# A change to a kernel

A Trainium2 kernel in raw Bass. Each change is traced through the code before it is run; then its result is given, and at the end why.

## The kernel

This version passes the check below. Parts that the changes do not touch are left out, as marked.

~~~python
from contextlib import ExitStack
import numpy as np
import concourse.bass as bass
from concourse import mybir
F32 = mybir.dt.float32
F32R = mybir.dt.float32r
BF16 = mybir.dt.bfloat16
I32 = mybir.dt.int32
U16 = mybir.dt.uint16
ACT = mybir.ActivationFunctionType
ALU = mybir.AluOpType
AX = mybir.AxisListType
P = 128
B, S, D = 8, 128, 128
# ... lines 15 to 22 left out
def spin(k, pe, bank, n):
    for _ in range(n):
# ... lines 25 to 27 left out
        self.sem, self.total = sem, 0
    def take(self, count):
        base = self.total
        self.total += count
        return Share(self.sem, base)
class Share:
    def __init__(self, sem, base):
        self.sem, self.base = sem, base
# ... lines 36 to 39 left out
        self.eng, self.sem, self.base, self.n = eng, sem, 0, 0
# ... lines 41 to 132 left out
class Attention:
    STEPS = 2 * B
    def __init__(self, k, norm, turn, kind, setup=None, behind=None):
        self.k, self.norm, self.turn, self.kind = k, norm, turn, kind
        self.setup, self.behind = setup, behind
        self.H = 8 if kind == "context" else 16
        self.dh = D // self.H
# ... lines 140 to 143 left out
        self.v = k.ctx.rearrange("t (b n) -> t b n", b=B)[:, :, P:CTX] if kind == "context" else k.v_tok if self.proj else k.xn
# ... lines 145 to 170 left out
    def tensor(self, pe, tail=None):
# ... lines 172 to 190 left out
        for s in range(self.STEPS + 4):
# ... lines 192 to 217 left out
            if tail is not None and s >= self.STEPS - 2:
                tail(pe, s - self.STEPS)
# ... lines 220 to 349 left out
    def vector(self, dve, after, tail=None):
# ... lines 351 to 367 left out
        for s in range(self.STEPS + (5 if self.kind == "packed" else late)):
# ... lines 369 to 377 left out
            if tail is not None and s >= self.STEPS:
                tail(dve, s - self.STEPS)
# ... lines 380 to 465 left out
    def pool(self, pool, after, first, then=None):
# ... lines 467 to 551 left out
    def scalar(self, act, tail=None):
# ... lines 553 to 560 left out
        for s in range(2, self.STEPS + 4):
# ... lines 562 to 569 left out
                if s <= self.STEPS + 1:
                    self.outputs(act, (s - 3) // 2)
                if self.proj and s >= 5:
                    self.outputs_turned(act, (s - 5) // 2)
            if tail is not None and s >= self.STEPS - 1:
                tail(act, s - self.STEPS)
    def values(self, act, h):
        k = self.k
        bank = (OB, MB)[h] if self.kind == "packed" else 2 + h
        act.wait_ge(*self.vp_done.upto(h + 1))
        act.activation(k.v_tok[:, 4 * h:4 * h + 4, :], k.ps[:, bank, :].rearrange("t (b n) -> t b n", b=4), ACT.Copy)\
            .then_inc(self.v_ready.sem, 1)
    def queries(self, act, h):
        k = self.k
        act.wait_ge(*self.qk_done.upto(2 * h + 1))
        act.activation(k.q_all[:, h * HALF:(h + 1) * HALF], k.ps[:, 0 if h else 2, :], ACT.Copy, scale=Q_SCALE)\
            .then_inc(self.q_ready.sem, 1)
    def weights(self, act, s):
        k = self.k
        i = s % 2
        act.wait_ge(*self.max_ready.upto(s + 1))
        if s >= 2:
            act.wait_ge(*self.pt_done.upto(s - 1))
        for j in range(self.hp):
            at = j % self.per * P
            e = act.activation(k.pair[i][:, j, 0:self.T], k.ps[:, 2 * i + j // self.per, at:at + self.T], ACT.Exp,
                               bias=k.nmx[i][:, j:j + 1])
        e.then_inc(self.p_ready.sem, 1)
    def outputs(self, act, b):
        k = self.k
        act.wait_ge(*self.av_done.upto(2 * b + 2))
        if b:
            act.wait_ge(*self.back_done.upto(b))
        act.activation(k.o_aug, k.ps[:, OB, 0:2 * P], ACT.Copy).then_inc(self.o_ready.sem, 1)
    def outputs_turned(self, act, b):
        k = self.k
        act.wait_ge(*self.ot_done.upto(b + 1))
        if b:
            act.wait_ge(*self.y_done.upto(b))
        act.activation(k.oT, k.ps[:, MB, 2 * P:3 * P], ACT.Copy).then_inc(self.oT_ready.sem, 1)
class Experts:
    def __init__(self, k, norm, turn, kind):
        self.k, self.norm, self.turn, self.kind = k, norm, turn, kind
        self.nf = 2 if kind == "bit" else 4
        self.func = {"gelu": ACT.Gelu, "bit": ACT.Silu}.get(kind, ACT.Relu)
        self.routed = kind != "dense"
        self.b2 = kind in ("relu", "gelu", "gate")
        if kind == "dense":
            self.order = [(1, 0), (1, 1)]
        else:
            first = ["shared", 0, 1] if kind == "bit" else [0, 1]
            split = 3 if kind == "bit" else 6
            self.order = [(e, h) for h in range(2) for e in first] + [(e, h) for e in range(2, split) for h in range(2)] + \
                [(e, h) for h in range(2) for e in range(split, 8)]
        self.items = len(self.order)
        self.last = [max(n for n, it in enumerate(self.order) if it[1] == h) for h in range(2)]
        self.second_at = {"bit": 2, "dense": 0, "gelu": 1, "gate": 1}.get(kind, 0)
        sig = k.sig
        self.h_done = sig["ff_h_done"].take(self.items * self.nf)
        self.h_ready = sig["ff_h_ready"].take(self.items * self.nf)
        self.singles = 4 if kind == "gate" else 1
        self.o_done = sig["ff_o_done"].take(self.items + self.singles - 1)
        self.acc_done = sig["ff_acc_done"].take(self.items + self.singles - 1)
        self.x_split = sig["ff_x_split"].take(2)
        self.x_high, self.x_low = k.bit_x_parts if kind == "bit" else k.x_parts
        if self.routed:
            self.router_done = sig["ff_router_done"].take(2)
        if kind != "bit":
            self.w1_loaded, self.w2_loaded, self.w1_split = [], [], []
            for p in range(2):
                n = 4 if self.routed else p
                self.w1_loaded.append(k.w1_loaded[p].take(16 * n))
                self.w2_loaded.append(k.w2_loaded[p].take(16 * n))
                self.w1_split.append(sig[f"ff_w1_split{p}"].take(n))
        if self.b2:
            self.w_ready = sig["ff_w_ready"].take(1)
            self.w_turned = sig["ff_w_turned"].take(1)
            self.wT_ready = sig["ff_wT_ready"].take(1)
            self.b2_done = sig["ff_b2_done"].take(1)
        if kind in ("gelu", "gate", "bit"):
# ... lines 650 to 655 stand in the diff
    def last_of(self, e):
        return max(self.index(e, h) for h in range(2))
    def sync(self, sp, w1, w2, before=()):
        for other in before:
            sp.wait_ge(*other.o_done.upto(other.items))
        if self.kind == "dense":
            self.load_w1(sp, w1, 1)
            self.load_w2(sp, w2, 1)
            return
        for e in range(2):
            self.load_w1(sp, w1[e], e)
            self.load_w2(sp, w2[e], e)
        for e in range(2, 8):
            sp.wait_ge(*self.w1_split[e % 2].upto(e // 2))
            self.load_w1(sp, w1[e], e)
            sp.wait_ge(*self.o_done.upto(self.last_of(e - 2) + 1))
            self.load_w2(sp, w2[e], e)
# ... lines 673 to 679 stand in the diff
            self.route_logits(pe, 0)
        self.layer1(pe, 0)
        if beside is not None:
            beside(pe, -1)
        for n in range(self.items):
            if n == self.second_at:
                self.turn.tensor_half(pe, 1)
                if self.kind == "bit":
                    spin(k, pe, 2, 5)
                    self.route_logits(pe, 1)
                elif self.routed:
                    self.route_logits(pe, 0)
                if self.kind == "gate":
                    spin(k, pe, PT0 + 1, 4)
                if self.kind == "gelu":
                    self.route_logits(pe, 1)
            if self.kind == "dense":
                self.layer2(pe, n)
            if n + 1 < self.items:
                self.layer1(pe, n + 1)
                if n == self.second_at and self.kind in ("relu", "gate"):
                    self.route_logits(pe, 1)
            elif tail is not None:
                tail(pe)
            if beside is not None:
                beside(pe, n)
            if self.kind != "dense":
                self.layer2(pe, n)
            if self.b2 and n == 2:
                self.turn_weights(pe)
            if self.b2 and n == 3:
                self.biases(pe)
    def route_logits(self, pe, h):
        k = self.k
        R = {"gelu": 12}.get(self.kind, 8)
        bank = 6 + h if self.kind == "bit" else 6
        pe.wait_ge(*self.turn.xT_ready.upto(h + 1))
        for t in range(4 * h, 4 * h + 4):
            m = pe.matmul(k.ps[:, bank, 16 * t:16 * t + R], k.xnT[:, t * P:(t + 1) * P], k.router[self.kind],
                          start=True, stop=True)
        m.then_inc(self.router_done.sem, 1)
    def turn_weights(self, pe):
        k = self.k
        pe.wait_ge(*self.w_ready.upto(1))
        pe.transpose(k.ps[0:64, 7, 0:P], k.w[:, :], k.ident).then_inc(self.w_turned.sem, 1)
    def biases(self, pe):
        k = self.k
        pe.wait_ge(*self.wT_ready.upto(1))
        k.arrived(pe, "b2")
        for h in range(2):
            m = pe.matmul(k.ps[:, 6 + h, :], k.wT_small, k.b2_blocks[self.kind][:, h * HALF:(h + 1) * HALF],
                          start=True, stop=True)
        m.then_inc(self.b2_done.sem, 1)
    def layer1(self, pe, n):
        k = self.k
        e, h = self.order[n]
        pe.wait_ge(*self.x_split.upto(h + 1))
        if self.kind == "bit":
            at = 0 if e == "shared" else (e + 1) * 256
            signs = k.bit_w1T[:, at:at + 256]
            parts = [(signs, self.x_high), (signs, self.x_low)]
        else:
            p = e % 2
            pe.wait_ge(*self.w1_split[p].upto(e // 2 + 1))
            parts = [(k.w1_high[p], self.x_high), (k.w1_low[p], self.x_high), (k.w1_high[p], self.x_low)]
        for c in range(self.nf):
            if n:
                pe.wait_ge(*self.h_ready.upto(self.nf * (n - 1) + c + 1))
            for j, (w, x) in enumerate(parts):
                m = pe.matmul(k.ps[:, c, :], w[:, c * P:(c + 1) * P], x[:, h * HALF:(h + 1) * HALF],
                              start=j == 0, stop=j == len(parts) - 1)
            m.then_inc(self.h_done.sem, 1)
    def layer2(self, pe, n):
        k = self.k
        e, h = self.order[n]
        if n >= 2:
            pe.wait_ge(*self.acc_done.upto(n - 1))
        if self.kind == "dense":
            pe.wait_ge(*self.turn.xT_ready.upto(h + 1))
            self.residual(pe, n, 0)
        pe.wait_ge(*self.h_ready.upto(self.nf * (n + 1)))
        if self.kind == "bit":
# ... lines 762 to 768 stand in the diff
                self.residual(pe, n, j)
            for c in range(self.nf):
                m = pe.matmul(k.ps[:, self.bank(n, j), j * P:(j + 1) * P], k.hT[n % 2][:, c, j * P:(j + 1) * P], w2[c],
                              start=c == 0 and self.kind != "dense", stop=c == self.nf - 1)
            if j == 3 or n == self.items - 1 and self.singles == 4:
                m.then_inc(self.o_done.sem, 1)
    def residual(self, pe, n, j):
        k = self.k
        at = self.order[n][1] * HALF + j * P
        pe.matmul(k.ps[:, 4 + n % 2, j * P:(j + 1) * P], k.xnT[:, at:at + P], k.ident, start=True, stop=False)
    def scalar(self, act, rates=None, beside=None):
        k = self.k
        for n in range(self.items):
            if n == self.second_at + 1:
                self.turn.scalar_half(act, 1)
                if self.kind == "bit":
                    self.exponentials(act, 0, k.logit[:, 0:4, :])
                if self.kind == "gelu":
                    self.exponentials(act, 0, k.lang)
            if n == 3 and self.kind == "gelu":
                self.exponentials(act, 1, k.logit)
                rates(act)
            self.hidden(act, n)
            if beside is not None:
                beside(act, n)
            if n == 4 and self.kind == "bit":
                self.exponentials(act, 1, k.logit[:, 4:8, :])
            if n == 2 and self.kind == "gate":
                self.exponentials(act, 0, k.logit)
            if self.b2 and n == 3:
                act.wait_ge(*self.w_turned.upto(1))
                act.activation(k.wT_small, k.ps[0:64, 7, 0:P], ACT.Copy).then_inc(self.wT_ready.sem, 1)
    def exponentials(self, act, r, arg):
        act.wait_ge(*self.l_ready.upto(r + 1))
        act.activation(arg[:, :, :], arg[:, :, :], ACT.Exp, scale=-1.0 if self.kind == "gate" else 1.0)\
            .then_inc(self.e_ready.sem, 1)
    def hidden(self, act, n):
        k = self.k
        e, h = self.order[n]
        if n >= 2:
            act.wait_ge(*self.o_done.upto(n - 1))
        for c in range(self.nf):
            act.wait_ge(*self.h_done.upto(self.nf * n + c + 1))
            bias, scale = 0.0, 1.0
            if self.kind == "bit":
                j = c if e == "shared" else 2 * e + 2 + c
                scale = k.bit_scale[:, j:j + 1]
            else:
                j = k.col[self.kind + "_b1"] + c + (4 * e if self.routed else 0)
                bias = k.cols[:, j:j + 1]
            act.activation(k.hT[n % 2][:, c, :], k.ps[:, c, :], self.func, bias=bias, scale=scale)\
                .then_inc(self.h_ready.sem, 1)
    def vector_start(self, dve, split_first=True):
        if split_first:
            self.split_x(dve, 0)
        self.norm.normal(dve, 1)
        if self.kind == "bit":
            self.bit_ranks(dve, 0)
        self.split_x(dve, 1)
        if self.kind == "bit":
            self.add(dve, 0, self.k.x)
            self.bit_gates(dve, 0)
        elif self.routed:
            self.route(dve)
    def split_x(self, dve, h):
        dve.wait_ge(*self.turn.xT_ready.upto(h + 1))
        self.split(dve, self.k.dchain, self.k.xnT, self.x_high, self.x_low, h * HALF).then_inc(self.x_split.sem, 1)
    def vector(self, dve, after=None, done=None, last=None):
        k, c = self.k, self.k.dchain
        splits = {}
        if self.b2:
            splits = {self.last_of(e - 2) - 1: e for e in range(2, 8)}
        for n in range(self.items):
            if n == 3 and self.kind == "bit":
                self.bit_ranks(dve, 1)
            if n or self.kind != "bit":
                self.add(dve, n, k.x)
            if n == 3 and self.kind == "bit":
                self.bit_gates(dve, 1)
            if n in splits:
# ... lines 849 to 851 left out
            if self.b2 and n == 3:
                dve.wait_ge(*self.b2_done.upto(1))
                dve.wait_ge(*self.acc_done.upto(4))
                for h in range(2):
                    c.link(dve.tensor_tensor(k.x[:, 4 * h:4 * h + 4, :], k.x[:, 4 * h:4 * h + 4, :],
                                             k.ps[:, 6 + h, :].rearrange("s (b d) -> s b d", d=D), ALU.add))
# ... lines 858 to 879 left out
    def add(self, dve, n, acc):
# ... lines 881 to 885 left out
        if self.kind == "dense":
            ins = dve.tensor_tensor(acc[:, 4 * h:4 * h + 4, :], bcast(k.dense_b2, 1, 4),
                                    k.ps[:, 4 + n % 2, :].rearrange("s (b d) -> s b d", d=D), ALU.add)
        elif e == "shared":
            ins = dve.tensor_tensor(acc[:, 4 * h:4 * h + 4, :], acc[:, 4 * h:4 * h + 4, :],
                                    k.ps[:, 4 + n % 2, :].rearrange("s (b d) -> s b d", d=D), ALU.add)
# ... lines 892 to 903 left out
    def route(self, dve):
# ... lines 905 to 912 left out
        if self.kind == "gate":
# ... lines 914 to 920 left out
        if self.kind == "gelu":
# ... lines 922 to 942 left out
        if self.kind == "relu":
# ... lines 944 to 979 left out
class Depool:
# ... lines 981 to 1001 left out
    def add(self, dve, h):
        k = self.k
        dve.wait_ge(*self.y_done.upto(h + 1))
        k.dchain.link(dve.tensor_tensor(k.x[:, 4 * h:4 * h + 4, :], k.x[:, 4 * h:4 * h + 4, :],
                                        k.ps[:, self.banks[h], :].rearrange("s (b d) -> s b d", d=D), ALU.add))
# ... lines 1007 to 1039 left out
class Mamba:
# ... lines 1041 to 1247 left out
    def gates(self, act, h):
        k = self.k
        for c in range(2):
            act.wait_ge(*self.in_done.upto(2 * h + c + 1))
            act.activation(k.gate[:, c, h * HALF:(h + 1) * HALF], k.ps[:, 6 - 2 * c + h, :], ACT.Silu)                .then_inc(self.gate_ready.sem, 1)
# ... lines 1253 to 1277 left out
    def vector(self, dve, after):
# ... lines 1279 to 1305 left out
        for h in range(2):
            dve.wait_ge(*self.out_done.upto(h + 1))
            c_.link(dve.tensor_tensor(k.x[:, 4 * h:4 * h + 4, :], k.x[:, 4 * h:4 * h + 4, :],
                                      k.ps[:, h, :].rearrange("s (b d) -> s b d", d=D), ALU.add))
# ... lines 1310 to 1327 left out
    def gated(self, dve):
# ... lines 1329 to 1333 left out
        for b in range(B):
# ... lines 1335 to 1337 left out
            t = dve.scalar_tensor_tensor(k.yg[:, 1, at], k.ps[:, 4 + b // 4, b % 4 * P:(b % 4 + 1) * P],
                                         k.s_last[:, 1, b:b + 1], k.gate[:, 1, at], ALU.add, ALU.mult)
            if b % 4 == 3:
                t.then_inc(self.yg_ready.sem, 1)
    def pool(self, pool):
# ... lines 1343 to 1348 left out
        for s in range(self.steps):
# ... lines 1350 to 1363 left out
            if s == self.N + 6:
                pool.wait_ge(*self.gate_ready.upto(4))
                k.pchain.settle()
                pool.tensor_tensor(k.yg[:, 0, :], k.yg[:, 0, :], k.gate[:, 0, :], ALU.mult).then_inc(self.yg_ready.sem, 1)
class WideCross:
# ... lines 1369 to 1394 left out
    def sync(self, sp, null_v):
        k = self.k
        sp.wait_ge(*self.turn.xT_ready.upto(2))
        sp.dma_start(k.wv[M:M + 1, :].rearrange("o (h d) -> o h d", h=self.H), bcast(null_v, 1, self.H))\
# ... lines 1399 to 1639 left out
COL = {name: sum(n for _, n in ROWS[:j]) for j, (name, _) in enumerate(ROWS)}
NROWS = sum(n for _, n in ROWS)
WIDE = ["ln1_g", "ln1_b", "ln2_g", "ln2_b", "dense_b2", "b_in0", "b_in3", "g_init0", "g_init3", "ln_scale", "ln_bias"]
LOADS = {"x": 1, "x_late": 1, "first": 1, "l0": 6, "lens": 1, "rows": len(ROWS), "routers": 3, "gates": 3, "pool_consts": 1,
         "masks": 1, "ctx": 1, "keys": 6, "wide": len(WIDE) + 4, "b2": 24, "bit": 11, "l3": 2, "mamba": 6, "null_k": 2,
# ... lines 1645 to 1664 left out
class Setup:
# ... lines 1666 to 1736 left out
    def vector_context(self, dve, part):
        k, c = self.k, self.k.dchain
        if part < 2:
            k.arrived(dve, "ctx")
            for b in range(4 * part, 4 * part + 4):
                c.step(dve.bn_stats(k.bn[0:M, b, :], k.ctx[0:M, b * CTX:(b + 1) * CTX]))
# ... lines 1743 to 1796 left out
    def pool_counts(self, pool):
# ... lines 1798 to 1801 left out
        pool.tensor_tensor(k.ctx_n[0:M, :, :], k.ctx[0:M, :].rearrange("p (b c) -> p b c", c=CTX)[:, :, 0:D],
                           bcast(k.ctx_ms[0:M, :], 2, D), ALU.mult).then_inc(self.ctxn_ready.sem, 1)
# ... lines 1804 to 1816 left out
    def tensor_raw(self, pe):
# ... lines 1818 to 1820 left out
        for b in range(B):
            m = pe.matmul(k.ps[:, b // 4, b % 4 * P:(b % 4 + 1) * P], k.pickT[0:M, b * P:(b + 1) * P],
                          k.patches[0:M, b * D:(b + 1) * D], start=b % 4 == 0, stop=True, skip_group_check=True)
            if b % 4 == 3:
                m.then_inc(self.pooled_done.sem, 1)
    def tensor_context(self, pe, h):
        k = self.k
        if h == 0:
            k.arrived(pe, "ctx")
            pe.wait_ge(*self.raw_ready.upto(2))
        for b in range(4 * h, 4 * h + 4):
            for c in range(2):
# ... lines 1833 to 1835 left out
                t = pe.transpose(k.ps[:, j // 4 % 2, j % 4 * P:j % 4 * P + M],
                                 k.ctx[0:M, b * CTX + c * P:b * CTX + (c + 1) * P], k.ident[0:M, 0:M])
# ... lines 1838 to 1907 left out
        self.rounded = t("rounded", 1)
        self.turned = t("turned", 9)
        self.in_sbuf = t("in_sbuf", 9)
    def vector(self, dve):
        k, c = self.k, self.k.dchain
        k.arrived(dve, "bit")
        for j, (raw, n, width) in enumerate(((k.bit_raw1, 18, P), (k.bit_raw2, 9, 2 * P))):
            sc = k.bit_scale[:, 18 * j:18 * j + n]
            c.link(dve.tensor_reduce(sc, raw[:, :, :], AX.X, ALU.add, apply_absolute_value=True))
            c.link(dve.tensor_scalar(sc, sc, 1.0 / width, 1e-5, ALU.mult, ALU.max))
        c.step(dve.tensor_scalar(k.bit_half[:, :], k.bit_scale[:, :], 0.5, None, ALU.mult))
        dve.tensor_scalar(k.bit_mhalf[:, :], k.bit_scale[:, :], -0.5, None, ALU.mult).then_inc(self.scale_ready.sem, 1)
    def pool(self, pool):
        k, c = self.k, self.k.pchain
        pool.wait_ge(*self.scale_ready.upto(1))
        for j, (raw, n, width) in enumerate(((k.bit_raw1, 18, P), (k.bit_raw2, 9, 2 * P))):
            for t in range(n):
                q = slice(18 * j + t, 18 * j + t + 1)
                scale, times = (k.bit_scale[:, q], ALU.mult) if j else (1.0, ALU.mult)
                c.step(pool.tensor_scalar(k.bit_up[:, 0:width], raw[:, t, :], k.bit_half[:, q], scale, ALU.is_gt, times))
                c.link(pool.tensor_scalar(k.bit_down[:, 0:width], raw[:, t, :], k.bit_mhalf[:, q], scale, ALU.is_lt, times))
                last = pool.tensor_tensor(raw[:, t, :], k.bit_up[:, 0:width], k.bit_down[:, 0:width], ALU.subtract)
                if j == 1 and t == n - 1:
                    last.then_inc(self.rounded.sem, 1)
                else:
                    c.link(last)
    def tensor(self, pe):
        k = self.k
        pe.wait_ge(*self.rounded.upto(1))
        for e in range(9):
            if e >= 2:
                pe.wait_ge(*self.in_sbuf.upto(e - 1))
            for c in range(2):
                pe.transpose(k.ps[:, e % 2, c * P:(c + 1) * P], k.bit_raw1[:, 2 * e + c, :], k.ident)
            for c in range(2):
                t = pe.transpose(k.ps[:, e % 2, (2 + c) * P:(3 + c) * P], k.bit_raw2[:, e, c * P:(c + 1) * P], k.ident)
            t.then_inc(self.turned.sem, 1)
    def scalar(self, act):
        k = self.k
        for e in range(9):
            act.wait_ge(*self.turned.upto(e + 1))
            act.activation(k.bit_w1T[:, e * 256:(e + 1) * 256], k.ps[:, e % 2, 0:256], ACT.Copy)
            act.activation(k.bit_w2T[:, e * 256:(e + 1) * 256], k.ps[:, e % 2, 256:512], ACT.Copy)\
                .then_inc(self.in_sbuf.sem, 1)
class Arena:
    def __init__(self, tensor):
        self.tensor, self.at, self.most = tensor, 0, 0
    def take(self, *shape, dtype=F32):
        n = int(np.prod(shape))
        words = n if dtype == F32 else (n + 1) // 2
        v = self.tensor[:, self.at:self.at + words]
        if dtype == BF16:
            v = v.bitcast(BF16)
        self.at += (words + 7) // 8 * 8
        self.most = max(self.most, self.at)
        assert self.at <= self.tensor.shape[1], (self.at, self.tensor.shape)
        if len(shape) == 2:
            v = v.rearrange("p (a b) -> p a b", a=shape[0])
        elif len(shape) == 3:
            v = v.rearrange("p (a b c) -> p a b c", a=shape[0], b=shape[1])
        return v
    def rewind(self, at):
        self.at = at
class Kit:
    def arrived(self, eng, group):
        eng.wait_ge(self.loads[group], 16 * LOADS[group])
SIGNALS = """at_vb_ready at_vp_done at_qk_done at_turned_qk at_q_ready wc_clear var_ready rstd_ready
xn_ready x_turned xnT_ready at_kv_ready at_v_ready
at_clear sa_s_done sa_max_ready sa_p_ready sa_pt_done sa_pT_ready sa_av_done sa_o_ready
sa_back_done sa_on_ready sa_res_done sa_ot_done sa_y_done at_oT_ready ff_h_done ff_h_ready ff_o_done ff_acc_done
ff_router_done ff_w_ready ff_w_turned ff_wT_ready ff_b2_done ff_l_ready ff_e_ready ff_x_split ff_w1_split0
ff_w1_split1 dp_y_done other_var_ready other_rstd_ready an_bias_in mb_in_done mb_fill_ready mb_win_turned mb_winT_ready mb_taps_done mb_taps_ready mb_gate_ready mb_conv_done mb_u_ready
mb_dl_done mb_dl_ready mb_bc_ready mb_bc_rounded mb_dt_done mb_delta_ready mb_du_ready
mb_a_exp mb_started mb_pad_ready mb_b_done mb_c_done mb_c_ready mb_dA_ready mb_dbu_done
mb_scanned mb_sc_ready mb_y_done mb_lasts_ready mb_last_summed mb_y_read mb_yg_ready mb_out_done
wc_s_done wc_max_ready wc_p_ready wc_rec_ready wc_pn_ready wc_pt_done wc_pT_ready wc_y_done wc_y_ready
wc_q_done wc_k_done wc_k_ready wc_av_done wc_o_ready wc_v_done wc_q_ready wc_v_ready su_w_turned
su_w_ready su_flipped su_small_turned su_small_ready su_idx_ready su_idx_turned su_idxT_ready su_edges_ready
su_count_done su_edge_ready su_plug_done su_plug_ready su_pick_ready su_pick_turned su_pickT_ready other_x_turned
other_xnT_ready su_ms_ready other_xn_ready su_spread_done su_patches_ready su_raw_ready su_raw_used su_pooled_done
# ... lines 1988 to 1994 stand in the diff
    with ctx:
        k = Kit()
        k.sig = {n: Signal(ctx.enter_context(nc.semaphore(n))) for n in SIGNALS}
        k.loads = {n: ctx.enter_context(nc.semaphore("ld_" + n)) for n in LOADS}
        k.w1_loaded = [Signal(ctx.enter_context(nc.semaphore(f"w1_loaded{p}"))) for p in range(2)]
        k.w2_loaded = [Signal(ctx.enter_context(nc.semaphore(f"w2_loaded{p}"))) for p in range(2)]
        preset = ctx.enter_context(nc.semaphore("preset"))
        stored = ctx.enter_context(nc.semaphore("stored"))
        chains = [ctx.enter_context(nc.semaphore(n)) for n in ("vector_chain", "scalar_chain", "pool_chain")]
        k.pooled_ready = k.sig["su_pooled_ready"].take(1)
        keep = Arena(ctx.enter_context(nc.sbuf_tensor("keep", [P, KEEP_WORDS], F32)))
        work = Arena(ctx.enter_context(nc.sbuf_tensor("work", [P, WORK_WORDS], F32)))
        k.ps = ctx.enter_context(nc.psum_tensor("banks", [P, 8, HALF], F32))
        early = keep.take(3 * P + 6)
        k.ident, k.cosT, k.sinT = (early[:, j * P:(j + 1) * P] for j in range(3))
        k.head_of4, k.head_of2 = early[:, 3 * P:3 * P + 4], early[:, 3 * P + 4:3 * P + 6]
        lower = keep.take(64)
        k.lower = lower.rearrange("p (a b) -> p a b", a=8)
        halves = keep.take(3 * P, dtype=BF16)
        k.ident16, k.causal, k.band = (halves[:, j * P:(j + 1) * P] for j in range(3))
        k.x, k.xn, k.r = (keep.take(B, D) for _ in range(3))
        k.xnT = keep.take(TOK)
        k.mv, k.bn = keep.take(B, 2), keep.take(B, 6)
        k.var_eps, k.rstd = keep.take(B), keep.take(B)
        k.minus_half, k.ones = keep.take(1), keep.take(P)
        k.one_col = k.ones[:, 0:1]
        k.one16 = keep.take(2, dtype=BF16)
        k.cols, k.col = keep.take(NROWS), COL
        k.routerT = keep.take(20)
        gates = keep.take(2, 8)
        k.router = {"relu": gates[:, 0, :], "gate": gates[:, 1, :], "gelu": k.routerT[:, 0:12], "bit": k.routerT[:, 12:20]}
        wide = keep.take(len(WIDE), D)
        k.wide = {n: wide[:, j, :] for j, n in enumerate(WIDE)}
        k.ln1_g, k.ln1_b, k.dense_b2 = k.wide["ln1_g"], k.wide["ln1_b"], k.wide["dense_b2"]
        bias = keep.take(36)
        k.router_b = {"relu": bias[:, 0:8], "gelu": bias[:, 8:16], "gate": bias[:, 16:24], "bit": bias[:, 28:36]}
        k.lang_b = bias[:, 24:28]
        k.wT = keep.take(6, P)
        k.l0_wvT, k.l0_woT = k.wT[:, 2, :], k.wT[:, 3, :]
        l3_qkv, k.l3_wo = keep.take(3 * D), keep.take(D)
        k.l3_qk, k.l3_wv = [l3_qkv[:, 0:D], l3_qkv[:, D:2 * D]], l3_qkv[:, 2 * D:3 * D]
        blocks = keep.take(3, TOK)
        k.b2_blocks = {n: blocks[0:64, j, :] for j, n in enumerate(("relu", "gelu", "gate"))}
        k.ctx, k.ctxT = keep.take(B * CTX), keep.take(2, B * M)
        k.pooled_raw = keep.take(B, D)
        k.key_row, k.key_b, k.null_k = keep.take(B * M), keep.take(1), keep.take(1)
        k.bit_w2T = keep.take(9 * 256)
        k.mb_win, k.mb_conv, k.mb_wx, k.wx_all = keep.take(4 * P), keep.take(8, 2 * P), keep.take(2, 96), keep.take(2, P)
        k.mb_wdt, k.mb_wout = keep.take(2 * P)[0:64, :], keep.take(2, D)
        k.a_log, k.a_exp, k.a_neg, k.s_last = keep.take(2, 16), keep.take(2, 16), keep.take(32), keep.take(2, B)
        k.w, k.logit, k.lang, k.lp = keep.take(64), keep.take(B, 8), keep.take(B, 4), keep.take(B, 5)
        k.peak = keep.take(B)
        k.w1 = [keep.take(HALF) for _ in range(2)]
        k.w2 = [keep.take(4, D) for _ in range(2)]
        k.bit_scale, k.bit_half, k.bit_mhalf = (keep.take(27) for _ in range(3))
        at = keep.at
# ... lines 2051 to 2056 stand in the diff
        k.bc, k.bc_low = parts[64:128, 0:TOK], parts[96:128, 0:TOK]
        rounded.rewind(0)
        k.q_high, k.q_low = ([rounded.take(P) for _ in range(2)] for _ in range(2))
        k.kb_high, k.kb_low = ([rounded.take(4, P) for _ in range(2)] for _ in range(2))
        k.k_high, k.k_low = (rounded.take(P) for _ in range(2))
        k.w1_high, k.w1_low = ([parts[:, (2 * j + p) * HALF:(2 * j + p + 1) * HALF] for p in range(2)] for j in range(2))
        k.x_parts, k.bit_x_parts = ([v[:, j * TOK:(j + 1) * TOK] for j in range(2)] for v in (k.bit_w1T, parts))
        k.p = [work.take(16, P) for _ in range(2)]
        k.pT4 = [work.take(4, P) for _ in range(2)]
        k.pair = [k.p[0][:, 0:8, :], k.p[0][:, 8:16, :]]
        k.mx, k.nmx = ([work.take(16) for _ in range(2)] for _ in range(2))
        k.total, k.rec = ([work.take(16) for _ in range(2)] for _ in range(2))
        at = work.at
        k.terms = [v.rearrange("p h t -> p (h t)") for v in k.p]
        k.q_all, k.k_all, k.v_tok = work.take(TOK), work.take(TOK), work.take(B, D)
        k.oT, k.o_tok, k.o_aug = work.take(P), work.take(P), work.take(2 * P)
        late = work.take(3 * P)
        k.upto_here, k.iota, k.filter = (late[:, j * P:(j + 1) * P] for j in range(3))
        k.idxT, k.edge, k.plug = work.take(B), work.take(B), work.take(B)
        k.ctx_mv, k.ctx_ms = work.take(B, 2), work.take(B)
        k.w_raw = k.terms[0][:, TOK:TOK + 6 * P].rearrange("p (a b) -> p a b", a=6)
        k.rows, k.router_rows = k.pT4[1][:, 0, :], k.pT4[1][:, 1, :]
        k.w_flip = k.pT4[0][:, 0:2, :]
        k.l0_qk = [k.wT[:, 0, :], k.w_flip[:, 0, :], k.wT[:, 1, :], k.w_flip[:, 1, :]]
        k.edges = k.r.rearrange("p b d -> p (b d)")[:, 0:4 * P].bitcast(BF16).rearrange("p (b t) -> p b t", b=B)
        k.lens, k.cum, k.idx, lens = (k.k_all[0:B, j * M:(j + 1) * M] for j in range(4))
        k.lens_i, k.key_mask = lens.bitcast(I32), k.key_row[0:96, :].bitcast(I32)
        k.key16 = k.pT4[0].rearrange("p a b -> p (a b)").bitcast(BF16)[0:96, 0:B * M]
        k.three = k.pT4[1][:, 2, 0:P // 2].bitcast(BF16)[0:96, :]
        k.pick = k.pooled_raw.rearrange("p b t -> p (b t)")[:, 0:B * M].rearrange("p (b t) -> p b t", b=B)
        k.ctx_n = k.r
        k.pickT, k.patches = k.terms[1][:, 0:TOK], k.terms[1][:, TOK:2 * TOK]
        k.pooled3 = k.pooled_raw
        after_attention = work.at
        k.v_block = [work.take(16, 32) for _ in range(2)]
        k.pT = [work.take(8, P) for _ in range(2)]
        work.rewind(after_attention)
        k.hT = [work.take(4, HALF) for _ in range(2)]
        work.rewind(0)
        k.more, k.same, k.rank, k.wT_route = work.take(B, 8, 8), work.take(B, 8, 8), work.take(B, 8), work.take(P)
        k.bit_up, k.bit_down = work.take(2 * P), work.take(2 * P)
        work.rewind(at)
        k.qT, k.woT = work.take(8, P), work.take(8, P)
        k.wpT = [work.take(8, P) for _ in range(2)]
        work.rewind(0)
        k.gate, k.u = work.take(2, TOK), work.take(2, TOK)
        k.delta, k.du, k_sC = work.take(2, TOK), work.take(2, TOK), work.take(2, TOK)
        at = work.at
        work.take(2, TOK)
        s2 = work.take(2, TOK)
        work.rewind(at)
        k.kT, k.wv = work.take(8, M + 1), work.take(16 * 64)
        work.rewind(at)
        k.xpad = work.take(8, 131)
        k.dA = [k.u[:, c, :].rearrange("p (b t) -> p b t", t=S) for c in range(2)]
        k.yg = k.du
        k.s, k.sC = [s2[:, c, :] for c in range(2)], [k_sC[:, c, :] for c in range(2)]
        k.dlT = s2[0:64, 0, :]
        k.cb = [k.xnT, k.r[:, :, :].rearrange("p b d -> p (b d)")]
        k.mb_taps = k.mb_conv.rearrange("p n o -> p (n o)")[:, 0:4 * 2 * P].rearrange("p (n o) -> p n o", n=4)
        k.mb_winT = k.p[0][:, 0:2, :]
        k.s_lasts = k.w1[0][:, 0:2 * 16 * B].rearrange("p (c n b) -> p c n b", c=2, b=B)
        k.wT_small = k.wT_route[0:64, :]
        col = lambda name: k.cols[:, COL[name]:COL[name] + 1]
        setup = Setup(k)
        bits = BitWeights(k)
        n0 = Norm(k)
        t0 = Turn(k, n0)
        l0_attn = Attention(k, n0, t0, "rope", setup)
        n1 = Norm(k, again=True)
        t1 = Turn(k, n1, scale=col("g_res0"))
        l0_cross = Depool(k, n1, t1, k.wT[:, 4, :], setup)
        n2 = Norm(k)
        t2 = Turn(k, n2)
        l0_ffn = Experts(k, n2, t2, "relu")
        n3 = Norm(k)
        t3 = Turn(k, n3, (OB, MB))
        l1_attn = Attention(k, n3, t3, "self")
        n4 = Norm(k, src=k.r)
        t4 = Turn(k, n4, (0, PT0 + 1), scale=col("ln1_g"), bias=col("ln1_b"))
# ... lines 2137 to 2143 left out
        l1_ffn = Experts(k, n7, t7, "gelu")
# ... lines 2145 to 2162 left out
        l3_ffn = Experts(k, n14, t14, "gate")
        block = ctx.enter_context(nc.Block())
        @block.sync
        def _(sp):
            issued = dict.fromkeys(LOADS, 0)
            def load(group, dst, src):
                sp.dma_start(dst, src).then_inc(k.loads[group], 16)
# ... lines 2170 to 2180 left out
            load("ctx", k.ctx[0:M, :].rearrange("s (b c) -> s b c", c=CTX), a["ctx_2048"].rearrange("b s c -> s b c"))
# ... lines 2182 to 2200 left out
            for name, v in (("ln1_g", "L1_attn_ln1_g"), ("ln1_b", "L1_attn_ln1_b"), ("ln2_g", "L1_attn_ln2_g"),
# ... lines 2202 to 2204 left out
                load("wide", k.wide[name], on_all(a[v][0:D]))
            sp.wait_ge(preset, PRESETS)
# ... lines 2207 to 2209 left out
            for j, name in enumerate(("L0_ffn_b2", "L1_ffn_b2", "L3_ffn_b2")):
                for t in range(B):
                    load("b2", blocks[8 * t:8 * t + 8, j, t * D:(t + 1) * D], a[name])
# ... lines 2213 to 2228 left out
            l0_ffn.sync(sp, a["L0_ffn_w1"], a["L0_ffn_w2"])
            l1_dense.sync(sp, a["L1_attn_W1"], a["L1_attn_W2"], before=(l0_ffn,))
            l1_ffn.sync(sp, a["L1_ffn_w1"], a["L1_ffn_w2"], before=(l1_dense,))
            sp.wait_ge(*bits.in_sbuf.upto(9))
# ... lines 2233 to 2235 left out
            l2_cross.sync(sp, a["L2_xattn_null_kv"][1:2])
            issued["null_v"] += 1
            l3_ffn.sync(sp, a["L3_ffn_W1"], a["L3_ffn_W2"], before=(l1_ffn,))
            sp.wait_ge(*l3_ffn.acc_done.upto(l3_ffn.last[0] + 1))
            sp.dma_start(out[0:4].rearrange("b s d -> s b d"), k.x[:, 0:4, :]).then_inc(stored, 16)
            for b in range(4, B):
                sp.wait_ge(*l3_ffn.acc_done.upto(l3_ffn.last[1] + b - 3))
                sp.dma_start(out[b], k.x[:, b, :]).then_inc(stored, 16)
            sp.wait_ge(stored, 80)
# ... lines 2245 to 2305 left out
        def _(pe):
# ... lines 2307 to 2309 left out
            l0_attn.tensor(pe, tail=pooled_first)
# ... lines 2311 to 2317 left out
            l0_ffn.tensor(pe, tail=lambda pe: t3.tensor_half(pe, 0))
            l1_attn.tensor(pe, tail=lambda pe, j: t4.tensor_half(pe, 0) if j == -1 else None)
# ... lines 2320 to 2325 left out
            l1_cross.tensor(pe, tail=lambda pe, j: t7.tensor_half(pe, 0) if j == -1 else None)
            spin(k, pe, 1, 3)
            l1_ffn.tensor(pe, tail=lambda pe: t8.tensor_half(pe, 0))
# ... lines 2329 to 2337 left out
            l3_attn.tensor(pe, tail=depool_first)
# ... lines 2339 to 2362 left out
        def _(dve):
# ... lines 2364 to 2390 left out
            l1_attn.vector(dve, n4, tail=lambda dve, j: l1_dense.split_x(dve, 0) if j == 0 else None)
            l1_dense.vector_start(dve, split_first=False)
            dense_sums(dve)
            l1_cross.vector(dve, n7, tail=lambda dve, j: l1_ffn.split_x(dve, 0) if j == 0 else None)
# ... lines 2395 to 2407 left out
            l3_attn.vector(dve, n13, tail=depool_sums)
# ... lines 2409 to 2416 left out
        def _(act):
# ... lines 2418 to 2422 left out
            l0_attn.scalar(act, tail=pooled_copies)
# ... lines 2424 to 2430 left out
            l1_attn.scalar(act, tail=lambda act, j: t4.scalar_half(act, 0) if j < 0 else None)
# ... lines 2432 to 2435 left out
            l1_cross.scalar(act, tail=lambda act, j: t7.scalar_half(act, 0) if j < 0 else None)
# ... lines 2437 to 2446 left out
            l3_attn.scalar(act, tail=depool_copies)
            l3_ffn.scalar(act, beside=lambda act, n: t13.scalar_half(act, 1) if n == 0 else None)
        @block.gpsimd
        def _(pool):
# ... lines 2451 to 2475 left out
def kernel(**inputs):
# ... lines 2477 to 2484 left out
    out = nc.dram_tensor("out_0_dram", (B, S, D), F32, kind="ExternalOutput").ap()
    decoder(nc, args, out)
    return _run(nc, [arrays], core_ids=[0]).results[0]["out_0_dram"]
~~~

## The check

Each version is built for the chip and then run in the instruction-level simulator with its race detector on. The run must end, and the outputs must be finite and agree with the reference within bounds. A version can fail by a data race, a semaphore race, a deadlock, NaN or inf, wrong values, a read of memory that it has not written, or a refusal by the build. The simulator fills memory that was never written with NaN and refuses most reads of bytes that still belong to an earlier tile. The race detector takes semaphore waits and drains, with what follows from them, as order. Queue order serves between TensorE's matmuls and transposes, except in the row-tile case below; on another engine it does not order a compute instruction's write after an earlier compute instruction's read, whatever the distance. It also counts as data races, when nothing orders them, two engines on one PSUM bank and 32-partition quadrant, reads included; two matmuls from different row tiles of one tiling mode into one bank and quadrant; and two Pool instructions in which different Q7 cores both read or both write the same 16 partitions, the cores being counted from each operand's start partition. A wait on an engine's compute instruction covers its earlier compute instructions. Most reads of SBUF or PSUM bytes last written under another tensor's name are refused, padding included.

## Change 1, to the kernel above

~~~diff
--- before.py
+++ after.py
@@ -650,6 +650,7 @@
             self.l_ready = sig["ff_l_ready"].take(1 if kind == "gate" else 2)
             self.e_ready = sig["ff_e_ready"].take(1 if kind == "gate" else 2)
     def index(self, e, h):
+        if self.kind == "gelu": self.x_high = self.k.tail_r
         return self.order.index((e, h))
     def bank(self, n, j):
         return (4 + n % 2, 0, 1, 2)[j] if self.singles == 4 and n == self.items - 1 else 4 + n % 2
@@ -673,7 +674,7 @@
     def load_w1(self, sp, w1, e):
         sp.dma_start(self.k.w1[e % 2][:, :], w1).then_inc(self.w1_loaded[e % 2].sem, 16)
     def load_w2(self, sp, w2, e):
-        sp.dma_start(self.k.w2[e % 2][:, :, :], w2.rearrange("(c p) d -> p c d", p=P)).then_inc(self.w2_loaded[e % 2].sem, 16)
+        sp.dma_start((self.k.w2g if self.kind in ("relu","gate") else self.k.w2)[e % 2][:, :, :], w2.rearrange("(c p) d -> p c d", p=P)).then_inc(self.w2_loaded[e % 2].sem, 16)
     def tensor(self, pe, tail=None, beside=None):
         k = self.k
         if self.kind == "bit":
@@ -762,7 +763,7 @@
             at = 0 if e == "shared" else (e + 1) * 256
             w2 = [k.bit_w2T[:, at + c * P:at + (c + 1) * P] for c in range(2)]
         else:
-            w2 = [k.w2[e % 2][:, c, :] for c in range(4)]
+            w2 = [(k.w2g if self.kind in ("relu","gate") else k.w2)[e % 2][:, c, :] for c in range(4)]
             pe.wait_ge(*self.w2_loaded[e % 2].upto(16 * (e // 2 + 1)))
         for j in range(4):
             if self.kind == "dense" and j:
@@ -1988,7 +1989,7 @@
 su_keyrow su_pooled_ready bw_scale_ready bw_rounded bw_turned bw_in_sbuf""".split()
 ROUNDED_WORDS = 9 * 256 + 5 * 512
 WORK_WORDS = 14848
-KEEP_WORDS = 53200 - WORK_WORDS - ROUNDED_WORDS
+KEEP_WORDS = 53200 - WORK_WORDS - ROUNDED_WORDS - 1024
 PRESETS = 8
 def decoder(nc, a, out):
     ctx = ExitStack()
@@ -2051,6 +2052,9 @@
         k.bit_raw1, k.bit_raw2 = keep.take(18, P), keep.take(9, 2 * P)
         keep.rewind(at)
         k.wq, k.wkv, k.wout = keep.take(8 * P), keep.take(2, 2048), keep.take(8, D)
+        with nc.sbuf_tensor("tail", [P, 1024], F32) as tail:
+            k.w2g = [tail[:, j * 512:(j + 1) * 512].rearrange("p (a b) -> p a b", a=4) for j in range(2)]
+        k.tail_r = ctx.enter_context(nc.sbuf_tensor("tail_r", [P, 1024], F32R))
         rounded = Arena(ctx.enter_context(nc.sbuf_tensor("rounded", [P, ROUNDED_WORDS], F32R)))
         k.bit_w1T, parts = rounded.take(9 * 256), rounded.take(4 * HALF)
         k.fold = rounded.take(32)
~~~

### Trace

1. Hunks in order.
   - `index` gains a side effect: for kind gelu, `self.x_high = self.k.tail_r`.
   - `load_w2` sends relu and gate weights to `k.w2g[e % 2]`. Dense and gelu keep `k.w2`.
   - `layer2` reads the same choice.
   - `KEEP_WORDS` falls by 1024.
   - `tail` [P,1024] F32 is opened and closed, leaving two `w2g` views of 512 words. `tail_r` [P,1024] F32R is then opened and kept. No semaphore or PSUM bank changes.

2. Does `keep` still fit? `KEEP_WORDS` was 53200-14848-4864 = 33488 and is now 32464.
   - Takes through `one16`: 392+64+192+3072+1024+16+48+8+8+8+128+8 = 4968.
   - Leaving out NROWS (r), `routerT` to `l3_wo` add 24+16+1408+40+768+384+128, giving 7736.
   - Blocks 3072 give 10808. With CTX = 256, ctx 2048 gives 12856.
   - `ctxT` 16M, `pooled_raw` 1024, `key_row` 8M and two eights give 13896+24M.
   - `bit_w2T` 2304, the mamba tensors 3008+512+112, small tensors 208, w1 and w2 2048, scales 96 give 22184+24M+r.
   - The larger overlay is 1024+4096+1024 = 6144, against 4608 for the raw bits. The top is 28328+24M+r.
   - M and r stand in unprinted lines. `key16` caps B*M at 1024, so M is at most 128 and the top at most 31400+r. That leaves 1064 words for the parameter columns. The assertion should hold.

3. Does SBUF fit? The four kept tensors sum to 32464+14848+1024+4864 = 53200 words, 212800 bytes, the old total. The Trainium skill's SBUF size table leaves about 208 KiB. `tail` is released before `tail_r` opens, so its 4096 bytes are reused and the two names share addresses.

4. When does gelu's `x_high` change? `index` is reached through `last_of`. `l1_ffn.sync` calls `self.last_of(e - 2)` for e = 2..7, and the sync body is the first engine body in the text. `self.last` in the constructor does not call it. Later, `split_x` and `layer1` for gelu both see `tail_r`, so writer and reader agree. Shape [P,1024] serves slices 0:512 and 512:1024, and F32R is the dtype of the old operand. The body of `split` is left out; its arguments otherwise keep their roles.

5. Relu phase on `tail`. The DMA for expert 0 writes words 0..511, expert 1 words 512..1023, each a full [P,4,128]. PE waits `w2_loaded[e % 2].upto(16 * (e // 2 + 1))`: 16 at e=0, 32 at e=2, 64 at e=6. Expert 2's load waits `o_done.upto(self.last_of(0) + 1)`: order is (0,0),(1,0),(0,1),(1,1), so 3. Expert 7's waits for expert 5's last item, index 11 in (2,0)...(5,1), hence 12. All reuse is guarded exactly as before, and reads carry the name `tail`.

6. Can gelu's DVE write of `tail_r` overtake a relu weight read? The DVE adds for `l0_ffn` follow its layer 2 results; that wait is in left-out lines of `add`. Independently, `l1_ffn.split_x(dve, 0)` waits `turn.xT_ready`, and t7's PE turn is issued after all of `l0_ffn.tensor`; a wait on a PE instruction covers its earlier ones. The DMA writes are ordered through PE's waits. Closed.

7. Does gelu read bytes last written as `tail`? Half 0 is written through `split_x(dve, 0)`, then `x_split` 1; half 1 gives 2. `layer1` waits `self.x_split.upto(h + 1)` before reading slice h. Each 512-word half is fully rewritten under `tail_r`.

8. Can gate's first weight DMA overwrite live gelu activations? `l3_ffn.sync(..., before=(l1_ffn,))` makes SP wait `other.o_done.upto(other.items)`, 16. The increment sits on the last layer 2 matmul; `layer1(pe, 15)` is issued before `layer2(pe, 14)`, so every `x_high` read is earlier on PE. PE had waited for DVE's writes. That orders both WAR and WAW.

9. Gate's reads use `tail`, after its DMAs rewrote 512 words under `tail`. A middle trip, e=4, waits for 48 on parity 0. The last, e=7, waits 64 on parity 1. The four split final outputs alter the o_done tail, beyond any load wait.

10. Do leftovers depend on old places? Gelu and dense load `k.w2` themselves; dense uses index 1 only. Gelu no longer writes the first TOK of `bit_w1T`, which BitWeights fills before layer 1 of the bit experts reads it. F32 `w2g` beside F32 `hT` is the former operand pairing.

11. Nothing found fails. The riskiest access is gate's first write of `w2g` over `tail_r`; the `before` loop's `o_done` wait closes it. Residual doubt lies in the unprinted column count and `split`. The forecast is a pass.

Verdict before the run: it passes the check (chance of passing: 84 in 100).

### Result

The version passed the check.

## Why change 1 passed

A near version read memory that it had not written, or went out of bounds:

~~~text
RuntimeError: Attempt to read data for sbuf tensor tail_r (id: 9) accessed memory that's potentially conflicting with
  - tail (line 2054, 
~~~

From that version to this one:

~~~diff
--- before.py
+++ after.py
@@ -651,4 +651,5 @@
             self.e_ready = sig["ff_e_ready"].take(1 if kind == "gate" else 2)
     def index(self, e, h):
+        if self.kind == "gelu": self.x_high = self.k.tail_r
         return self.order.index((e, h))
     def bank(self, n, j):
@@ -674,5 +675,5 @@
         sp.dma_start(self.k.w1[e % 2][:, :], w1).then_inc(self.w1_loaded[e % 2].sem, 16)
     def load_w2(self, sp, w2, e):
-        sp.dma_start(self.k.w2[e % 2][:, :, :], w2.rearrange("(c p) d -> p c d", p=P)).then_inc(self.w2_loaded[e % 2].sem, 16)
+        sp.dma_start((self.k.w2g if self.kind in ("relu","gate") else self.k.w2)[e % 2][:, :, :], w2.rearrange("(c p) d -> p c d", p=P)).then_inc(self.w2_loaded[e % 2].sem, 16)
     def tensor(self, pe, tail=None, beside=None):
         k = self.k
@@ -742,5 +743,4 @@
             p = e % 2
             pe.wait_ge(*self.w1_split[p].upto(e // 2 + 1))
-            pe.matmul(k.ps[:, 0, :], k.w2r[p][:, 0, :], self.x_high[:, 0:512], start=True, stop=True)
             parts = [(k.w1_high[p], self.x_high), (k.w1_low[p], self.x_high), (k.w1_high[p], self.x_low)]
         for c in range(self.nf):
@@ -764,5 +764,5 @@
             w2 = [k.bit_w2T[:, at + c * P:at + (c + 1) * P] for c in range(2)]
         else:
-            w2 = [k.w2[e % 2][:, c, :] for c in range(4)]
+            w2 = [(k.w2g if self.kind in ("relu","gate") else k.w2)[e % 2][:, c, :] for c in range(4)]
             pe.wait_ge(*self.w2_loaded[e % 2].upto(16 * (e // 2 + 1)))
         for j in range(4):
@@ -2047,4 +2047,5 @@
         k.peak = keep.take(B)
         k.w1 = [keep.take(HALF) for _ in range(2)]
+        k.w2 = [keep.take(4, D) for _ in range(2)]
         k.bit_scale, k.bit_half, k.bit_mhalf = (keep.take(27) for _ in range(3))
         at = keep.at
@@ -2053,7 +2054,6 @@
         k.wq, k.wkv, k.wout = keep.take(8 * P), keep.take(2, 2048), keep.take(8, D)
         with nc.sbuf_tensor("tail", [P, 1024], F32) as tail:
-            k.w2 = [tail[:, j * 512:(j + 1) * 512].rearrange("p (a b) -> p a b", a=4) for j in range(2)]
-        tail_r = ctx.enter_context(nc.sbuf_tensor("tail_r", [P, 1024], F32R))
-        k.w2r = [tail_r[:, j * 512:(j + 1) * 512].rearrange("p (a b) -> p a b", a=4) for j in range(2)]
+            k.w2g = [tail[:, j * 512:(j + 1) * 512].rearrange("p (a b) -> p a b", a=4) for j in range(2)]
+        k.tail_r = ctx.enter_context(nc.sbuf_tensor("tail_r", [P, 1024], F32R))
         rounded = Arena(ctx.enter_context(nc.sbuf_tensor("rounded", [P, ROUNDED_WORDS], F32R)))
         k.bit_w1T, parts = rounded.take(9 * 256), rounded.take(4 * HALF)
~~~

The two names share one place: `tail` is closed before `k.tail_r` is opened, so a read under either name needs its bytes last written under that name. The riskiest stretch is gelu, whose `layer1` reads `self.x_high`, now `k.tail_r`, where the relu weights lay as `tail`. `split_x` rewrites each 512-word half under `tail_r` and increments `x_split`, and `pe.wait_ge(*self.x_split.upto(h + 1))` stands before the matmuls. Gelu's own weights go to `k.w2` from `keep`, so no DMA writes `tail` during that phase. Gate then reloads `tail` after the `before` loop's `o_done` wait and reads only after `w2_loaded`.

The near version kept every kind's `k.w2` in `tail` and added `pe.matmul(k.ps[:, 0, :], k.w2r[p][:, 0, :], ...)`. In its printed lines nothing writes `w2r`, whose bytes were last loaded as `tail`. The message names exactly that: a read of `tail_r` conflicting with `tail`. The rule comes from the check: "Most reads of SBUF or PSUM bytes last written under another tensor's name are refused, padding included".

On a chip. No chip run of this version is shown, and a pass in the simulator leaves that open.

The trace in hindsight. The forecast was right. Step 7 decided it, with steps 8 and 9 for the way back to `tail`. Recounted: 32464+14848+1024+4864 = 53200 words, 212800 bytes; `o_done` waits of 3 and 12; `w2_loaded` values 48 at e=4 and 64 at e=7. Step 2 rested on unprinted values of M, CTX and NROWS, and step 4 on the left-out body of `split`. The pass settles that `keep` fits and that `split` into `tail_r` is accepted. Step 6 named left-out waits in `add`, and its second argument, through t7's turn on PE, has its calls and the `xT_ready` wait in printed lines, while the body of `Turn`, which ties `xT_ready` to that turn, is left out.

To carry over. When two tensor names reuse the same SBUF bytes, check for each phase that every byte read was rewritten under the reader's name, and that a wait orders that rewrite after the other name's last read.
